# A change to a kernel

A Trainium2 kernel in raw Bass. Each change is traced through the code before it is run; then its result is given, and at the end why.

## The inputs

The reference program's inputs, by name, type and shape:

~~~text
x: float32 [6250, 256]
src: int32 [100000]
dst: int32 [100000]
edge_weight: float32 [100000]
L0_mix_Wqkv: float32 [768, 256]
L0_mix_bqkv: float32 [768]
L0_mix_Wproj: float32 [256, 256]
L0_mix_bproj: float32 [256]
L0_mix_temperature: float32 [1, 8, 1, 1]
L0_ffn_gate_w: float32 [256, 16]
L0_ffn_gate_b: float32 [16]
L0_ffn_w1: float32 [16, 256, 512]
L0_ffn_b1: float32 [16, 512]
L0_ffn_w2: float32 [16, 512, 256]
L0_ffn_b2: float32 [16, 256]
L0_ffn_gamma: float32 [256]
L0_ffn_beta: float32 [256]
~~~

## The kernel

This version passes the check below. Parts that the changes do not touch are left out, as marked.

~~~python
from contextlib import ExitStack
import concourse.bass as bass
from concourse import mybir
ALU = mybir.AluOpType
ACT = mybir.ActivationFunctionType
AX = mybir.AxisListType
F32 = mybir.dt.float32
I32 = mybir.dt.int32
BF16 = mybir.dt.bfloat16
U32 = mybir.dt.uint32
P = 128
N = 6250
E = 100000
C = 256
H, D = 8, 32
X = 16
F = 512
FC = F // P
NT = 50
NP = NT * P
EB = 8
GB = 12
NBK = 49
CT = 16
# ... lines 25 to 31 stand in the diff
SPREAD = (N - P) // (P - 1)
assert SPREAD * (P - 1) + P - 1 < N
CW = CT * P + P
WID = NBK * CT
TG = 112
NTG = WID // TG
assert TG * NTG == WID and TG % CT == 0
BEND = [7, 14, 21, 28, 35, 42, 47, 49]
OHA = 6
CAP = (ET + 4) * P
LW = DUMMY + NBK * CAP
BIG = 16384
DW = 48
# ... lines 45 to 51 stand in the diff
assert EP % 2 == 0 and 2 * EP <= NB * EB and 2 * EP * P >= E + NBK * (P - 1)
# ... lines 53 to 59 stand in the diff
EPS_LN = 1e-5
U = 5
NU = NT // U
R = NP + P
ZW = C + 4
FT = 113
FTL = FT + 4
assert FT >= (2 * NK * P + X * (P - 1)) // P and FT % 4 == 1
ZR = X * R + 20 * P
def unit_tiles(u):
    return min(U, NK - u * U)
def width(b):
    return min(QB, NK - QB * b)
def batch_of(c):
    return sum(c >= end for end in BEND)
def first_edge(z):
    if z >= 2 * NQB:
        return EP
    if z >= 2 * (NQB - 1):
        left = EP - QP - sum(PERS) * (NQB - 1)
        return EP - left + (z % 2) * (left // 2)
    return QP + sum(PERS) * (z // 2) + PERS[0] * (z % 2)
GAPS = 7
def gap_edges(z):
    first, n = first_edge(z), first_edge(z + 1) - first_edge(z)
    cut = [first + -(-i * n // GAPS) for i in range(GAPS + 1)]
    return [range(cut[i], cut[i + 1]) for i in range(GAPS)]
def finish_edges(i):
    return range(KP + sum(FINS[:i]), KP + sum(FINS[:i + 1]))
def pair_order():
    order = [("edge", e) for e in range(QP)]
    for z in range(2 * NQB):
        for i, gap in enumerate(gap_edges(z)):
            if i < 2 and z and z % 2 == 0:
                order.append(("proj", QB * (z // 2 - 1) + 2 * i))
            order += [("edge", e) for e in gap]
    order.append(("proj", NK - 1))
    return {what: i for i, what in enumerate(order)}
ORDER = pair_order()
PAIRS = len(ORDER)
def sums(what, i):
    if what == "proj":
        return min(2, NK - i)
    return 1 if i < PAIRED else 2
def program(nc, x, srcT, dstT, wT, wqkvT, bqkv, wprojT, bproj, temp, gate_w, gate_b, w1, b1T, w2, b2,
            gamma, beta, out):
    with ExitStack() as ctx:
        def sb(name, shape, dt=F32):
            return ctx.enter_context(nc.sbuf_tensor(name, shape, dt))
        def sem(name):
            return ctx.enter_context(nc.semaphore(name))
        def sems(name, n):
            return [sem(f"{name}{i}") for i in range(n)]
        ds = bass.ds
        def window(t, offset, dims):
            a = t
            return bass.AP(tensor=a.tensor, offset=a.offset + offset, ap=[list(a.ap[0])] + dims)
        xn_dram = nc.dram_tensor("xn_dram", [NK * P, C], F32).ap()
        rec_dram = nc.dram_tensor("rec_dram", [2 * LW, 1], I32).ap()
        sort_dram = nc.dram_tensor("sort_dram", [NCH * 2 * CW, 1], I32).ap()
        bkt_dram = nc.dram_tensor("bkt_dram", [NRB, 64], I32).ap()
# ... lines 121 to 144 left out
        idxy = [sb(f"idxy{k}", [P, 1], I32) for k in range(4)]
# ... lines 146 to 148 left out
        big = sb("big", [P, 2 * X * 1024])
        used = [0]
        def part(shape, dt=F32):
            n = 1
            for k in shape[1:]:
                n *= k
            a = big[:, used[0]:used[0] + n]
            used[0] += n
            if dt != F32:
                a = a.bitcast(dt)
            if len(shape) == 3:
                a = a.rearrange("p (a b) -> p a b", a=shape[1])
            if len(shape) == 4:
                a = a.rearrange("p (a b c) -> p a b c", a=shape[1], b=shape[2])
            return a
# ... lines 164 to 172 left out
        ssc = part([P, 2 * H])
        unsorted = big[:, used[0]:used[0] + 15 * P]
        assert 15 * P <= 3 * NB * EB
        dstA = part([P, NB * EB], I32)
        locA = part([P, NB * EB])
        wA = part([P, NB * EB])
        iotaP = part([P, P])
        either = used[0]
        wqkv = part([P, 2, 3 * C])
        bqkv_b = part([P, 2 * C])
        scratch0 = used[0]
        qkvb = part([P, 2 * C])
        sq = part([P, 2 * C])
        ss = part([P, 2 * H])
        nrm = part([P, 2 * H])
        rn = part([P, 2 * H])
        kd = [part([P, H, DW]) for _ in range(2)]
        KX = 1 + 2 * P
        kx = [part([P, 2, KX]) for _ in range(2)]
        vb = [part([P, C]) for _ in range(2)]
        kk0 = part([P, H, 16, D])
        over = used[0]
        used[0] = either
        fin = [part([P, 512]) for _ in range(2)]
        ling = [part([P, 386]) for _ in range(2)]
        selT = part([P, 4, P])
        m2T = [part([P, 4, P]) for _ in range(2)]
        m16 = [part([P, P]) for _ in range(2)]
        linT = [part([P, P]) for _ in range(2)]
        gram = [part([P, P]) for _ in range(2)]
        gvec = [part([P, 1]) for _ in range(2)]
        cvec = [part([P, 1]) for _ in range(2)]
        qfree = used[0]
        used[0] = either
        dterm = part([P, 512])
        rden = part([P, 512])
        qT = [part([P, 512]) for _ in range(2)]
        assert used[0] <= either + 2308
        used[0] = qfree
        sqq = [part([P, 512]) for _ in range(2)]
        assert used[0] <= over - 4096
        used[0] = over
        oT0 = [part([P, 512]) for _ in range(2)]
        late0 = used[0]
        wdA = part([P, 2 * EB, P])
        wd = [wdA[:, k, :] for k in range(2 * EB)]
        gx = [part([P, C]) for k in range(GB)]
        ROW0 = 2 * X * 1024 - NK * C
        assert used[0] <= ROW0, used[0]
        rows = big[:, ROW0:].rearrange("p (t c) -> p t c", t=NK)
        used[0] = late0
        rg = [part([P, P]) for _ in range(NRB)]
        assert used[0] <= ROW0
        win = [unsorted[:, P * k:P * (k + 1)] for k in range(14)]
        tailz = unsorted[:, 14 * P:15 * P]
        used[0] = scratch0
        wE = part([P, ET])
        bktB = part([P, ET // 2], BF16)
        packed = part([P, ET])
        iotaB = part([P, WID // 2], BF16).rearrange("p (b t) -> p b t", t=CT)
        Bm = [part([P, WID // 2], BF16).rearrange("p (b t) -> p b t", t=CT) for _ in range(2)]
        tri = part([P, WID // 2], BF16)
        bsel = part([P, NTG * NBK], BF16).rearrange("p (g m) -> p g m", g=NTG)
        onesB = part([P, P // 2], BF16)
        rankB = part([P, P // 2], BF16)
        ttS = [part([P, 4], BF16) for _ in range(2)]
        fold4 = part([P, 32])
        rawI = part([P, CT], I32)
        pkI = part([P, 2, CT], I32)
        pkF = [part([P, 2, CT]) for _ in range(2)]
        iotaC = part([P, CT])
        hit = part([P, CT, CT])
        lw = [part([P, CT, 2, CT]) for _ in range(2)]
        ohs0 = part([P, CT * P])
        ohs = [ohs0.rearrange("p (t s) -> p t s", t=CT), None]
        perm4 = [part([P, P]) for _ in range(2)]
        permC = [part([P, P]) for _ in range(2)]
        ntab = [part([P, 7, 2 * NBK]) for _ in range(2)]
        tab0 = used[0]
        cupI = part([P, 7, NBK], I32)
        ncolI = part([P, 7, NBK], I32)
        cend = part([P, 7, NBK])
        cbeg = part([P, 7, NBK])
        usel = part([P, 7, NBK])
        vsel = part([P, 7, NBK])
        msel = part([P, 7, NBK])
        reset = part([P, 7, NBK])
        brun = part([P, 8, NBK])
        offs = part([P, 2, 7])
        jsel = part([P, NBK])
        fsel = part([P, NBK])
        bbase = part([P, NBK])
        fcupI = part([P, NBK], I32)
        fncolI = part([P, ENT], I32)
        fend = part([P, ENT])
        fbeg = part([P, ENT])
        frow = part([P, ENT])
        late13 = part([P, NRB])
        off = part([P, 1])
        pidx = part([P, 1])
        hi64 = part([P, 1])
        wordo = part([P, 1])
        colp = part([P, 1])
        colp128 = part([P, 1])
        colw = part([P, 1])
        tailw = part([P, 1])
        gbase = part([P, 7])
        p16I = part([P, 1], I32)
        p16 = part([P, 1])
        pidxI = part([P, 1], I32)
        pm32 = part([P, 1])
        colj = part([P, NRB])
        rowj = part([P, NRB])
        row13 = part([P, NRB])
        bk13 = part([P, NRB])
        rpk = part([P, 2, 64], I32)
        assert used[0] <= ROW0, used[0]
        bk13I = sb("bk13I", [P, NRB], I32)
# ... lines 291 to 297 stand in the diff
        dstI = part([P, ET], I32)
        bktI = part([P, ET], I32)
        locI = part([P, ET], I32)
        assert used[0] <= ROW0
        iotaBf = ohs0[:, 0:WID].rearrange("p (b t) -> p b t", t=CT)
        rankF = ohs0[:, 784:784 + P]
        triF = ohs0[:, 912:912 + TG]
        selR = ohs0[:, 1024:1536].rearrange("p (s i) -> p s i", s=16)
        selI = ohs0[:, 1536:2048].rearrange("p (s i) -> p s i", s=16)
        w1s = big[:, 0:X * 1024].rearrange("p (e c f) -> p e c f", e=X, c=2)
        w2s = big[:, X * 1024:2 * X * 1024].rearrange("p (e c f) -> p e c f", e=X, c=FC)
        mid = sb("mid", [P, 5128])
        zero = mid[:, 0:U * C]
        ohs[1] = mid[:, 1280:1280 + CT * P].rearrange("p (t s) -> p t s", t=CT)
        sel13b = mid[:, 1280:1280 + NRB * ENT].rearrange("p (g b) -> p g b", g=NRB)
        wrapF = mid[:, 3328:3840].rearrange("p (s i) -> p s i", s=16)
        bselI = mid[:, 3840:3840 + NTG * NBK].rearrange("p (g b) -> p g b", g=NTG)
        kk = [kk0, mid[:, 0:4096].rearrange("p (h s d) -> p h s d", h=H, s=16)]
        xT = [mid[:, 4096 + C * k:4096 + C * (k + 1)].rearrange("p (c n) -> p c n", c=2) for k in range(2)]
        oT = [oT0, [mid[:, 4096 + 512 * k:4608 + 512 * k] for k in range(2)]]
        feat = [[kk[k].rearrange("p h s d -> p (h s d)")[:, 512 * h:512 * (h + 1)] for h in range(4)] for k in range(2)]
        zt5 = [mid[:, o:o + U * ZW].rearrange("p (u c) -> p u c", u=U) for o in (2528, 3828, 0)]
        pad0 = mid[:, 4200:4200 + ZW]
        spread = big[:, ROW0 + 44 * C:ROW0 + 48 * C].bitcast(I32)
        late = sb("late", [P, 912])
        zT = [late[:, 2 * P * k:2 * P * (k + 1)].rearrange("p (c n) -> p c n", c=2) for k in range(2)]
        tileB = late[0:1, 0:NB * EB].bitcast(I32)
        lg = sb("lg", [P, U, X])
        m8 = sb("m8", [P, U, 8])
        i8 = sb("i8", [P, U, 8], U32)
        idf = sb("idf", [P, U, 2])
        ranks = late[:, 512:912].rearrange("p (k n) -> p k n", k=5)
        oh = [ranks[:, k, :].rearrange("p (u e) -> p u e", u=U) for k in range(2)]
        cc, rk, pk = (ranks[:, k, :].rearrange("p (u e) -> p u e", u=U) for k in (2, 3, 4))
        csum = sb("csum", [P, X])
        posf = sb("posf", [P, U, 2])
        idxz = [sb(f"idxz{k}", [P, U, 2], I32) for k in range(3)]
        padrow = mid[:, 2264:2264 + ZW]
        zt = [mid[:, ZW * k:ZW * (k + 1)] for k in range(2)]
        b2t = [mid[:, 520 + 256 * k:776 + 256 * k] for k in range(2)]
        w1c = [mid[:, 1032 + 1024 * k:2056 + 1024 * k].rearrange("p (c f) -> p c f", c=2) for k in range(2)]
        hT = [mid[:, 3080 + 512 * k:3592 + 512 * k].rearrange("p (c n) -> p c n", c=FC) for k in range(2)]
        yo = [mid[:, 4104 + 256 * k:4360 + 256 * k] for k in range(4)]
        cntR = sb("cntR", [P, X])
        ntl = lg[:, 0, :]
        endt = lg[:, 1, :]
# ... lines 344 to 350 left out
        rowI = late[0:1, 512:512 + FTL].bitcast(I32)
        expI = late[0:1, 512 + FTL:512 + 2 * FTL].bitcast(I32)
        etau = late[:, 512 + 2 * FTL:512 + 3 * FTL]
        tailI = sb("tailI", [1, X], I32)
        zc = [big[:, U * C * u:U * C * (u + 1)].rearrange("p (u c) -> p u c", u=U) for u in range(NU)]
        z1 = [big[:, U * C * (NU + u):U * C * (NU + u + 1)].rearrange("p (u c) -> p u c", u=U) for u in range(NU)]
        gamma_b = big[:, 2 * U * C * NU:2 * U * C * NU + C]
        bank = [ctx.enter_context(nc.psum_tensor(f"bank{k}", [P, 512], F32)) for k in range(4)]
        bqk = ctx.enter_context(nc.psum_tensor("bqk", [P, 1024], F32))
        b67 = ctx.enter_context(nc.psum_tensor("b67", [P, 1024], F32))
        b6, b7 = b67[:, 0:512], b67[:, 512:1024]
        ps_xT = bqk[:, 0:C]
        ps_pair = [b6, b7]
        ps_rank = [bqk[:, 0:WID], b67[:, 0:WID]]
        ps_tt = bank[2][0:TG, 0:NTG]
        ps_tot = bank[3][:, 0:2 * NBK]
        ps_perm = bank[0][:, 0:P]
        ps_fold = bank[1][0:32, 0:P]
        ps_rec = [(b6, b7)[k][:, 0:P] for k in range(2)]
        ps_bp = bank[2][:, 0:C]
        ps_Y = bqk[:, 0:512]
        ps_X = bqk[:, 512:1024]
        ps_zT = [b6[:, 0:C], b7[:, 0:C]]
        ps_lg = [bank[0][:, 0:U * X], bank[3][:, 0:U * X]]
        ps_rk = bank[1][:, 0:U * X]
        ps_cnt = bank[2][:, 0:X]
        ps_hT = [bank[2], bank[3]]
        ps_y2 = [bqk[:, 0:C], bqk[:, 512:512 + C]]
        s_const = sem("s_const")
        s_cload = sem("s_cload")
        s_zz = sem("s_zz")
        s_rz = sem("s_rz")
        s_bp = sem("s_bp")
        s_bpe = sem("s_bpe")
        s_accb = sem("s_accb")
        s_B = sem("s_B")
        s_tt = sem("s_tt")
        s_ttS = sem("s_ttS")
        s_rank = sem("s_rank")
        s_tot = sem("s_tot")
        s_totS = sem("s_totS")
        s_pos = sem("s_pos")
        s_pk = sem("s_pk")
        s_oha0 = sem("s_oha0")
        s_oha = sem("s_oha")
        s_lw = sem("s_lw")
        s_perm = sem("s_perm")
        s_perm4 = sem("s_perm4")
        s_fold = sem("s_fold")
        s_foldS = sem("s_foldS")
        s_sort = sems("s_sort", 2)
        s_idxs = sem("s_idxs")
        s_win = sems("s_win", 7)
        s_scat = sem("s_scat")
# ... lines 405 to 411 stand in the diff
        s_bktst = sem("s_bktst")
        s_bktld = sem("s_bktld")
        s_add = sem("s_add")
        s_off = sem("s_off")
        s_etab = sem("s_etab")
        s_zero = sem("s_zero")
        s_dve = sem("s_dve")
        s_act = sem("s_act")
        s_ask = sem("s_ask")
        s_xin = sems("s_xin", 2)
        s_xn = sem("s_xn")
        s_xnst = sem("s_xnst")
        s_d = sem("s_d")
        s_pair = sem("s_pair")
        s_gath = sems("s_gath", GB // 2)
        s_xTp = sem("s_xTp")
        s_xT = sem("s_xT")
        s_qkv = sem("s_qkv")
        s_bias = sem("s_bias")
        s_sq = sem("s_sq")
        s_kk = sem("s_kk")
        s_acc = sem("s_acc")
        s_mom = sem("s_mom")
        s_vb = sem("s_vb")
        s_qr = sem("s_qr")
        s_kx = sem("s_kx")
        s_kd = sem("s_kd")
        s_fin = sem("s_fin")
        s_finT = sem("s_finT")
        s_m2T = sem("s_m2T")
        s_corr = sem("s_corr")
        s_qT = sem("s_qT")
        s_qTc = sem("s_qTc")
        s_sel = sem("s_sel")
        s_feat = sem("s_feat")
        s_ym = sem("s_ym")
        s_R = sem("s_R")
        s_t = sem("s_t")
        s_den = sem("s_den")
        s_denr = sem("s_denr")
        s_o = sem("s_o")
        s_w = sem("s_w")
        s_gst = sem("s_gst")
        s_grt = sem("s_grt")
        s_gsc = sem("s_gsc")
        s_df = sem("s_df")
        s_ew = sem("s_ew")
        s_zst = sems("s_zst", 3)
# ... lines 460 to 468 left out
        s_zsc = sems("s_zsc", 3)
# ... lines 470 to 476 left out
        s_ztin = sems("s_ztin", 2)
        s_b2in = sems("s_b2in", 2)
# ... lines 479 to 487 left out
        s_ysc = sems("s_ysc", 4)
        s_xb = sem("s_xb")
        s_zl = sems("s_zl", NU // 2)
# ... lines 491 to 505 left out
        def _(sp):
# ... lines 507 to 516 left out
            sp.dma_start(rec_dram[LW:LW + DUMMY, :].rearrange("(p r) o -> p (r o)", p=P),
                         zero[:, 0:DUMMY // P].bitcast(I32)).then_inc(s_rz, 16)
            sp.dma_start(sort_dram.rearrange("(n r) o -> n (r o)", r=CW)[:, CT * P:CW], zero[0:2 * NCH, 0:P].bitcast(I32)
# ... lines 520 to 526 left out
            sp.dma_start(rec_dram[0:DUMMY, :].rearrange("(p r) o -> p (r o)", p=P), spread).then_inc(s_rz, 16)
            sp.dma_start(z_dram[X * R:, :].rearrange("(r p) c -> p r c", p=P),
                         pad0.unsqueeze(1).broadcast_to([P, 20, ZW])).then_inc(s_pz, 16)
            def store_sorted(c):
                sp.wait_ge(s_foldS, c + 1)
                sp.dma_start(sort_dram[c * 2 * CW:(c + 1) * 2 * CW, :].rearrange("(w r) o -> w (r o)", w=2)[:, 0:CT * P]
                             .rearrange("w (c s) -> w c s", c=CT),
                             permC[c % 2][0:32, :].bitcast(I32)).then_inc(s_sort[c % 2], 16)
# ... lines 535 to 539 left out
            for c in range(NCH):
# ... lines 541 to 582 left out
            def load_b2(t, k):
                ex = sp.value_load(expI[0:1, ds(t, 1)], min_val=0, max_val=X - 1)
                sp.dma_start(b2t[k], bass.AP(tensor=b2.tensor, offset=b2.offset + ex * C, ap=[[0, P], [1, C]])).then_inc(s_b2in[k], 16)
# ... lines 586 to 617 left out
        def _(pool):
# ... lines 619 to 639 left out
            done(pool.iota(colj, [[64, NRB]], base=0, channel_multiplier=1, allow_small_or_imprecise_dtypes=True))
            done(pool.memset(hi64, 0.0))
            done(pool.memset(triF, 1.0))
            done(pool.iota(iotaC, [[1, CT]], base=BIG // P, channel_multiplier=0, allow_small_or_imprecise_dtypes=True))
            done(pool.iota(bselI, [[-(TG // CT), NTG], [1, NBK]], base=0, channel_multiplier=0, allow_small_or_imprecise_dtypes=True))
            masked(ident[:], [[-1, P]], ALU.not_equal, 0, 1, 1.0)
            masked(upper[:], [[1, P]], ALU.is_gt, 0, -1, 0.0)
            masked(triF, [[1, TG]], ALU.is_gt, 0, -1, 0.0)
            masked(hi64, [[0, 1]], ALU.is_ge, 63, -1, 1.0)
            masked(blk, [[-D, 4], [0, D]], ALU.is_ge, 0, 1, 0.0)
            masked(blk, [[D, 4], [0, D]], ALU.is_ge, D - 1, -1, 0.0)
            masked(vmask, [[0, 1]], ALU.is_ge, N - 1 - (NK - 1) * P, -1, 0.0)
            done(pool.iota(selR, [[1, 16], [1, D]], base=1, channel_multiplier=0, allow_small_or_imprecise_dtypes=True))
            done(pool.iota(selI, [[0, 16], [1, D]], base=0, channel_multiplier=0, allow_small_or_imprecise_dtypes=True))
            done(pool.iota(pidxI, [[0, 1]], base=0, channel_multiplier=1))
            done(pool.iota(spread.rearrange("p (g r) -> p g r", r=P), [[0, DUMMY // (P * P)], [SPREAD * P, P]], base=0, channel_multiplier=P))
            done(pool.memset(pad0, 0.0))
            pool.wait_ge(s_const, n[0])
            done(pool.iota(pad0[:, C:C + 1], [[0, 1]], base=NP, channel_multiplier=1, allow_small_or_imprecise_dtypes=True))
            assert n[0] == NCONST
            pool.wait_ge(s_rz, 48)
            pool.wait_ge(s_B, 1)
            pool.iota(tailz[0:64, :].bitcast(I32), [[SPREAD * P, P]], base=0, channel_multiplier=P).then_inc(s_tailm, 1)
            pool.memset(tailz[64:P, :], 0.0).then_inc(s_tailm, 1)
            pool.wait_ge(s_tailm, 2)
            first = 0
            for m, end in enumerate(BEND):
                k = m % 2
                pool.wait_ge(s_idxs, m + 1)
                for c in range(first, end):
                    pool.wait_ge(s_sort[c % 2], 16 * (c // 2 + 1))
                    if m >= 2:
                        pool.wait_ge(s_scat, 16 * BEND[m - 2])
                    pool.indirect_dma_start(out=win[7 * k + c - first].bitcast(I32), out_offset=None, in_=sort_dram,
                                            in_offset=bass.IndirectOffsetOnAxis(ap=idxg[k][:, c - first:c - first + 1], axis=0)
                                            ).then_inc(s_win[c - first], 16)
                if m == 0:
                    pool.wait_ge(s_bpe, 1)
                    pool.wait_ge(s_xn, NU)
                    for u in range(NU):
                        mine = acc[:, u * U:(u + 1) * U, :]
                        pool.tensor_tensor(mine, mine, bprojE.unsqueeze(1).broadcast_to([P, U, C]), ALU.add).then_inc(s_accb, 1)
                for c in range(first, end):
                    pool.wait_ge(s_win[c - first], 16 * (m + 1))
                    if c:
                        pool.wait_ge(s_scat, 16 * c)
                    pool.indirect_dma_start(out=rec_dram, in_=win[7 * k + c - first].bitcast(I32), in_offset=None,
                                            out_offset=bass.IndirectOffsetOnAxis(ap=idxs[k][:, c - first:c - first + 1], axis=0)
# ... lines 688 to 710 stand in the diff
                                        ).then_inc(s_gath[t // 2 % (GB // 2)], 16)
            def scatter_z(u, k):
                pool.wait_ge(s_idxz, u + 1)
                pool.sem_inc(s_here, 1)
                for j in range(unit_tiles(u)):
                    for m in range(2):
                        pool.indirect_dma_start(out=z_dram, in_=zt5[k][:, j, :], in_offset=None,
                                                out_offset=bass.IndirectOffsetOnAxis(ap=idxz[k][:, j, m:m + 1], axis=0)
                                                ).then_inc(s_zsc[k], 16)
            pool.wait_ge(s_gst, 1)
            pool.memset(padrow, 0.0).then_inc(s_dz, 1)
            pool.iota(thr, [[P, NT]], base=0, channel_multiplier=0, allow_small_or_imprecise_dtypes=True).then_inc(s_dz, 1)
            pool.iota(tau, [[1, FTL]], base=0, channel_multiplier=0, allow_small_or_imprecise_dtypes=True).then_inc(s_dz, 1)
            pool.wait_ge(s_dz, 3)
            pool.iota(padrow[:, C:C + 1], [[0, 1]], base=NP, channel_multiplier=1, allow_small_or_imprecise_dtypes=True).then_inc(s_dz, 1)
            for u in range(NU):
                scatter_z(u, u % 3)
            pool.wait_ge(s_gb, 16)
            for k in range(3):
                pool.wait_ge(s_zst[k], ZST[k])
            for t in range(FT):
                pool.wait_ge(f_ys, t + 1)
                if t >= 2:
                    pool.wait_ge(s_ysc[(t - 2) % 4], 16 * ((t - 2) // 4 + 1))
                pool.indirect_dma_start(out=sum_dram[t % 2], in_=yo[t % 4], in_offset=None,
                                        out_offset=bass.IndirectOffsetOnAxis(ap=idxy[t % 4][:, 0:1], axis=0),
                                        compute_op=ALU.add).then_inc(s_ysc[t % 4], 16)
                if 4 <= t < 4 + NK:
                    mine = acc[:, t - 4, :]
                    pool.tensor_tensor(mine, mine, beta_b[:], ALU.add).then_inc(s_xb, 1)
            pool.wait_ge(s_gb, 32)
            for u in range(NU):
                pool.wait_ge(s_fn, u + 1)
                n = unit_tiles(u)
                pool.tensor_tensor(zc[u][:, 0:n, :], zc[u][:, 0:n, :], gamma_b.unsqueeze(1).broadcast_to([P, n, C]), ALU.mult).then_inc(s_gm, 1)
        @block.scalar
        def _(act):
            act.dma_start(wqkv, wqkvT.rearrange("(c p) n -> p c n", p=P)).then_inc(s_cload, 16)
            act.dma_start(wproj, wprojT.rearrange("(c p) n -> p c n", p=P)).then_inc(s_cload, 16)
            act.dma_start(bqkv_b, bqkv[0:2 * C].partition_broadcast(P)).then_inc(s_cload, 16)
            act.dma_start(bvT, bqkv[2 * C:3 * C].rearrange("(c p) -> p c", p=P), allow_slow_non_contiguous=True).then_inc(s_cload, 16)
            act.dma_start(bproj_b, bproj.partition_broadcast(P)).then_inc(s_cload, 16)
            act.dma_start(temp_b, temp.partition_broadcast(P)).then_inc(s_cload, 16)
            act.dma_start(gb_b[:], gate_b.partition_broadcast(P)).then_inc(s_cload, 16)
            act.dma_start(gw[:], gate_w.rearrange("(c p) n -> p c n", p=P)).then_inc(s_cload, 16)
# ... lines 756 to 807 left out
            for c in range(NCH):
                if c:
                    sort_perm(c - 1)
                if c < NCH - 1:
                    sort_totals(c + 1)
                sort_slots(c)
                if c < NCH - 1:
# ... lines 815 to 821 left out
            sort_perm(NCH - 1)
            sort_fold(NCH - 1)
            def offsets(q):
                if 4 * q < 2 * EP:
                    if 4 * q >= 2 * EB:
                        act.wait_ge(s_pair, ORDER["edge", 2 * q - EB + 1] + 1)
                    act.wait_ge(s_recs, NRB)
# ... lines 829 to 833 left out
            def key_turn(s):
                k = s % 2
                if s >= SKIP:
                    offsets(2 * (s - SKIP) + 2)
# ... lines 838 to 845 left out
                if s >= SKIP:
                    offsets(2 * (s - SKIP) + 3)
# ... lines 848 to 853 left out
            for s in range(NK):
                if s == SKIP:
# ... lines 856 to 980 left out
        def _(v):
# ... lines 982 to 991 left out
            def link(ins):
                mark(ins)
                join()
            def loop(first, last, body):
                start = base[0] + n[0]
                per = body_steps[body]
                with v.Fori(first, last) as i:
                    base[0], n[0] = start + (i - first) * per, 0
                    body(i, False)
                    assert n[0] == per, n[0]
# ... lines 1002 to 1039 left out
            def places(m):
# ... lines 1041 to 1073 left out
                mark(v.scalar_tensor_tensor(out=usel[:, 0:w, :], in0=cbeg[:, 0:w, :], scalar=-float(P), in1=S_, op0=ALU.mult, op1=ALU.add))
                at = mark(v.scalar_tensor_tensor(out=vsel[:, 0:w, :], in0=cbeg[:, 0:w, :], scalar=-float(P), in1=brun[:, 0:w, :],
# ... lines 1076 to 1087 left out
                if m >= 2:
                    v.wait_ge(s_scat, 16 * BEND[m - 2])
                at = mark(v.scalar_tensor_tensor(out=idxg[k][:, 0:w], in0=offs[:, 0, 0:w], scalar=float(first * 2 * CW),
# ... lines 1091 to 1094 left out
            def sort_chunk(c):
# ... lines 1096 to 1099 left out
                if c + 2 < NCH:
# ... lines 1101 to 1125 left out
            def sort_setup():
# ... lines 1127 to 1132 left out
                mark(v.tensor_scalar(p16I, pidxI, 4, None, ALU.arith_shift_right))
                mark(v.tensor_scalar(fcupI[:, 0:1], pidxI, D - 1, None, ALU.bitwise_and))
                mark(v.scalar_tensor_tensor(out=rankB, in0=ident[:], scalar=float(BIG), in1=upper[:], op0=ALU.mult, op1=ALU.add))
                join()
                mark(v.tensor_copy(bktB, bktI))
                mark(v.scalar_tensor_tensor(out=packed, in0=dstI, scalar=float(P), in1=locI, op0=ALU.mult, op1=ALU.add))
                mark(v.tensor_copy(tri[:, 0:TG], triF))
                mark(v.tensor_copy(p16, p16I))
                mark(v.tensor_copy(pm32, fcupI[:, 0:1]))
                join()
                mark(v.tensor_scalar(bsel[:, :, 0:NBK], bselI, p16, None, ALU.is_equal))
                mark(v.tensor_scalar(bsel[:, :, NBK:2 * NBK], bselI, p16, None, ALU.is_gt))
                mark(v.tensor_scalar(fold4, iotaP[:, 0:32], pm32, None, ALU.is_equal))
                join()
                count(0)
                count(1)
                mark(v.tensor_scalar(brun[:, 0, :], iotaP[:, 0:NBK], float(CAP), float(DUMMY), ALU.mult, ALU.add))
                mark(v.tensor_scalar(bbase, iotaP[:, 0:NBK], float(CAP), float(DUMMY), ALU.mult, ALU.add))
                mark(v.tensor_scalar(wordo, hi64, float(LW), None, ALU.mult))
                mark(v.scalar_tensor_tensor(out=colp, in0=hi64, scalar=-64.0, in1=pidx, op0=ALU.mult, op1=ALU.add))
                mark(v.memset(reset, 1.0))
                mark(v.tensor_scalar(gbase, iotaP[:, 0:7], float(2 * CW), None, ALU.mult))
                mark(v.scalar_tensor_tensor(out=colj, in0=hi64.broadcast_to([P, NRB]), scalar=-64.0, in1=colj, op0=ALU.mult, op1=ALU.add))
                mark(v.tensor_scalar(wrapF, selR, float(D), -float(D), ALU.is_ge, ALU.mult))
                mark(v.tensor_scalar(selI, selI, pm32, None, ALU.is_equal))
                join()
                mark(v.memset(reset[:, :, 0:1], 0.0))
                mark(v.tensor_scalar(colp128, colp, float(P), None, ALU.mult))
                mark(v.scalar_tensor_tensor(out=colw, in0=colp, scalar=float(P), in1=wordo, op0=ALU.mult, op1=ALU.add))
                mark(v.scalar_tensor_tensor(out=gbase, in0=hi64.broadcast_to([P, 7]), scalar=float(CW), in1=gbase, op0=ALU.mult, op1=ALU.add))
                mark(v.tensor_scalar(tailw, colp, float(NBK), float(P), ALU.is_ge, ALU.mult))
                mark(v.scalar_tensor_tensor(out=rowj, in0=hi64.broadcast_to([P, NRB]), scalar=float(LW // P), in1=colj, op0=ALU.mult, op1=ALU.add))
                mark(v.tensor_tensor(wrapF, wrapF, selR, ALU.add))
                join()
                mark(v.tensor_tensor(tailw, tailw, colp, ALU.mult))
                mark(v.tensor_scalar(rowj, rowj, 128.0, None, ALU.add))
                mark(v.tensor_scalar(wrapF, wrapF, pm32, None, ALU.is_equal))
                v.wait_ge(s_bp, 1)
                v.tensor_tensor(bprojE, bproj_b, ps_bp, ALU.add).then_inc(s_bpe, 1)
                join()
                mark(v.tensor_tensor(tailw, tailw, wordo, ALU.add))
                mark(v.tensor_tensor(sel.rearrange("p g f -> p (g f)"), wrapF.rearrange("p s i -> p (s i)"),
                                     selI.rearrange("p s i -> p (s i)"), ALU.add))
                join()
            def sort_finish():
# ... lines 1178 to 1185 stand in the diff
                link(v.tensor_scalar(fncolI[:, once], fcupI, 1, None, ALU.bitwise_and))
                link(v.tensor_tensor(fncolI[:, twice], fcupI, fncolI[:, once], ALU.subtract))
                link(v.tensor_tensor_scan(fend, ones[:, 0:ENT], fncolI, 0.0, ALU.mult, ALU.add))
                link(v.tensor_tensor(fbeg, fend, fncolI, ALU.subtract))
                mark(v.scalar_tensor_tensor(out=frow[:, twice], in0=bbase, scalar=1.0 / P, in1=fbeg[:, twice], op0=ALU.mult, op1=ALU.subtract))
                link(v.scalar_tensor_tensor(out=frow[:, once], in0=bbase, scalar=1.0 / P, in1=fbeg[:, once], op0=ALU.mult, op1=ALU.subtract))
                link(v.tensor_tensor(frow[:, once], frow[:, once], fncolI[:, twice], ALU.add))
                mark(v.tensor_scalar(frow, frow, -128.0, None, ALU.add))
                wide = [P, NRB, ENT]
                v.wait_ge(s_perm, NCH)
                mark(v.tensor_tensor(sel13, fend.unsqueeze(1).broadcast_to(wide), colj.unsqueeze(2).broadcast_to(wide), ALU.is_gt))
                mark(v.tensor_tensor(sel13b, fbeg.unsqueeze(1).broadcast_to(wide), colj.unsqueeze(2).broadcast_to(wide), ALU.is_gt))
                join()
                mark(v.tensor_reduce(bk13, sel13, AX.X, ALU.add))
                link(v.tensor_tensor(sel13b, sel13, sel13b, ALU.subtract))
                link(v.tensor_tensor(sel13b, sel13b, frow.unsqueeze(1).broadcast_to(wide), ALU.mult))
                link(v.tensor_reduce(row13, sel13b, AX.X, ALU.add))
                v.tensor_tensor(idxr[:], row13, rowj, ALU.add).then_inc(s_idxr, 1)
                mark(v.tensor_scalar(late13, bk13, float(NBK), float(NBK), ALU.is_le, ALU.mult))
                link(v.tensor_scalar(bk13, bk13, -1.0, float(ENT), ALU.mult, ALU.add))
                v.tensor_tensor(bk13I[:], bk13, late13, ALU.subtract).then_inc(s_bkt, 1)
            def unpack():
                for g in range(NRB):
                    cols = slice(64 * g, 64 * (g + 1))
                    v.wait_ge(s_rect, g + 1)
                    mark(v.tensor_copy(wA[:, cols], ps_rec[g % 2][:, 64:P]))
                    link(v.tensor_copy(rpk[:, 0, :], ps_rec[g % 2][:, 0:64]))
                    mark(v.tensor_scalar(dstA[:, cols], rpk[:, 0, :], 7, None, ALU.arith_shift_right))
                    link(v.tensor_scalar(rpk[:, 1, :], rpk[:, 0, :], 127, None, ALU.bitwise_and))
                    v.tensor_copy(locA[:, cols], rpk[:, 1, :]).then_inc(s_recs, 1)
            def qrow(t):
                return flat(rows[:, ds(t, 1), :])
            def weights(q):
                if 4 * q < 2 * EP:
                    mine = wdA[:, 4 * q % (2 * EB):4 * q % (2 * EB) + 4, :]
                    v.wait_ge(s_off, 4 * (q + 1))
                    v.scalar_tensor_tensor(out=mine, in0=mine, scalar=0.0,
                                           in1=wA[:, 4 * q:4 * q + 4].unsqueeze(2).broadcast_to([P, 4, P]),
                                           op0=ALU.is_equal, op1=ALU.mult).then_inc(s_d, 1)
            def collect_edge(t):
                p = ORDER["edge", t // 2]
                for j in range(sums("edge", t // 2)):
                    bk = v.value_load(tileB[0:1, t + j:t + j + 1], min_val=0, max_val=NT - 1)
                    mine = flat(acc[:, ds(bk, 1), :])
                    if j == 0:
# ... lines 1231 to 1246 left out
            def key_turn(s):
                k = s % 2
                e = KE * (s - SKIP)
                def edges(a, b):
                    if s >= SKIP:
# ... lines 1252 to 1258 left out
                if s >= SKIP:
# ... lines 1260 to 1264 left out
                if s >= SKIP:
# ... lines 1266 to 1382 left out
            def gate_back(u):
# ... lines 1384 to 1407 left out
                mark(v.tensor_scalar(idcol[:], tokU[:], float(u * U * P), None, ALU.add))
# ... lines 1409 to 1449 left out
            for c in range(NCH):
# ... lines 1451 to 1456 left out
            for s in range(SKIP):
# ... lines 1458 to 1462 left out
            for s in range(SKIP, NK):
# ... lines 1464 to 1494 left out
            mark(v.tensor_scalar(expI, etau[0:1, :], float(X - 1), None, ALU.min))
            link(v.tensor_scalar(eregR, etau[0:1, :], float(R), None, ALU.mult))
            link(v.scalar_tensor_tensor(out=rowI, in0=stau, scalar=float(P), in1=eregR, op0=ALU.mult, op1=ALU.add))
# ... lines 1498 to 1546 left out
        def _(pe):
# ... lines 1548 to 1560 left out
                if c >= 2:
                    pe.wait_ge(s_pos, c - 1)
                for lo, hi in ((0, 512), (512, WID)):
                    pe.matmul(ps_rank[k][:, lo:hi], rankB, bm[:, lo:hi], start=True, stop=False, skip_group_check=True)
                pe.wait_ge(s_ttS, c + 1)
                for g in range(NTG):
                    held = ttS[k][0:TG, g:g + 1].broadcast_to([TG, P])
                    for lo, hi in ((TG * g, 512), (max(512, TG * g), WID)):
                        if lo < hi:
                            a = pe.matmul(ps_rank[k][:, lo:hi], held, tri[0:TG, lo - TG * g:hi - TG * g], start=False,
                                          stop=(g == NTG - 1), skip_group_check=True)
                a.then_inc(s_rank, 1)
                if c:
                    pe.wait_ge(s_totS, c)
                for g in range(NTG):
                    a = pe.matmul(ps_tot, ttS[k][0:TG, g:g + 1].broadcast_to([TG, P]), bsel[0:TG, g, :], start=(g == 0),
                                  stop=(g == NTG - 1))
                a.then_inc(s_tot, 1)
            def permute(c):
                k = c % 2
                pe.wait_ge(s_lw, c + 1)
                pe.wait_ge(s_oha, c + 1)
                if c:
                    pe.wait_ge(s_perm4, c)
                for t in range(CT):
                    a = pe.matmul(ps_perm[32 * (t % 4):32 * (t % 4 + 1), :], lw[k][:, t].rearrange("p w c -> p (w c)"),
                                  ohs[k][:, t, :], start=(t < 4), stop=(t >= CT - 4), skip_group_check=True)
                a.then_inc(s_perm, 1)
            def fold(c):
                pe.wait_ge(s_perm4, c + 1)
                if c:
                    pe.wait_ge(s_foldS, c)
                pe.matmul(ps_fold, fold4, perm4[c % 2], start=True, stop=True).then_inc(s_fold, 1)
            for c in range(2):
                a = pe.matmul(ps_bp, bvT[:, c:c + 1].broadcast_to([P, P]), wproj[:, c, :], start=(c == 0), stop=(c == 1))
            a.then_inc(s_bp, 1)
            pe.wait_ge(s_bpe, 1)
            totals(0)
            rank(0)
            for c in range(NCH):
                if c < NCH - 1:
                    totals(c + 1)
                    rank(c + 1)
                if c:
                    fold(c - 1)
                permute(c)
# ... lines 1607 to 1613 stand in the diff
            def open_pair(p):
                if p >= 2:
                    pe.wait_ge(s_add, ADDS[p - 1])
            def edge(e):
                p = ORDER["edge", e]
                open_pair(p)
                for j in range(2):
                    t = 2 * e + j
                    if e % 2 == 0 and j == 0:
                        pe.wait_ge(s_d, e // 2 + 1)
                    if j == 0:
                        pe.wait_ge(s_gath[e % (GB // 2)], 32 * (e // (GB // 2) + 1))
                    if e < PAIRED:
                        a = pe.matmul(ps_pair[p % 2][:, 0:C], wd[t % (2 * EB)], gx[t % GB], start=(j == 0), stop=(j == 1))
                    else:
                        a = pe.matmul(ps_pair[p % 2][:, C * j:C * (j + 1)], wd[t % (2 * EB)], gx[t % GB], start=True, stop=True)
                a.then_inc(s_pair, 1)
            def proj(i):
                p = ORDER["proj", i]
                b = i // QB
                pe.wait_ge(s_o, 2 * b + 2)
                open_pair(p)
                for j in range(min(2, NK - i)):
                    cols = slice(P * (i + j - QB * b), P * (i + j - QB * b + 1))
                    for c in range(2):
                        a = pe.matmul(ps_pair[p % 2][:, C * j:C * (j + 1)], oT[b % 2][c][:, cols], wproj[:, c, :],
                                      start=(c == 0), stop=(c == 1))
                a.then_inc(s_pair, 1)
            def moments(s, part_):
                k = s % 2
                if part_ == 0:
                    pe.wait_ge(s_kk, s + 1)
                    pe.wait_ge(s_vb, s + 1)
                    pe.wait_ge(s_kx, s + 1)
                if part_ < 2:
                    for j in range(4):
                        h = 4 * part_ + j
                        pe.matmul(bank[part_][D * j:D * (j + 1), :], vb[k][:, D * h:D * (h + 1)],
                                  kk[k][:, h].rearrange("p s i -> p (s i)"), start=(s == 0), stop=(s == NK - 1),
                                  skip_group_check=True)
                else:
                    for c in range(2):
                        pe.matmul(bank[2 + c][:, 0:KX], vb[k][:, P * c:P * (c + 1)], kx[k][:, c, :], start=(s == 0), stop=False,
                                  skip_group_check=True)
                        a = pe.matmul(bank[2 + c][:, KX:KX + 1 + P], kx[k][:, c, 1:1 + P], kx[k][:, c, 0:1 + P], start=False,
                                      stop=(s == NK - 1), skip_group_check=True)
# ... lines 1660 to 1674 left out
            def key_turn(s):
                def edges(a, b):
                    if s >= SKIP:
                        for i in range(a, b):
                            edge(KE * (s - SKIP) + i)
# ... lines 1680 to 1694 left out
            pe.wait_ge(s_pos, NCH)
            turn_xn(0)
            project_in(0)
            for s in range(SKIP):
                key_turn(s)
            turn_records()
            for s in range(SKIP, NK):
# ... lines 1702 to 1896 left out
~~~

## The check

Each version is built for the chip and then run in the instruction-level simulator with its race detector on. The run must end, and the outputs must be finite and agree with the reference within bounds. A version can fail by a data race, a semaphore race, a deadlock, NaN or inf, wrong values, a read of memory that it has not written, or a refusal by the build. The simulator fills memory that was never written with NaN and refuses most reads of bytes that still belong to an earlier tile.

## Change 1, to the kernel above

~~~diff
--- before.py
+++ after.py
@@ -25,7 +25,7 @@
 NCH = 49
 ET = NCH * CT
 assert ET * P >= E and NBK * P >= N
-NB = 112
+NB = 104
 NRB = NB * EB // 64
 assert NRB * 64 == NB * EB
 DUMMY = 1024 * P
@@ -45,7 +45,7 @@
 NK = NBK
 QB = 4
 NQB = (NK + QB - 1) // QB
-SKIP = 6
+SKIP = 4
 KE = 4
 KP = (NK - SKIP) * KE
 EP = 416
@@ -53,7 +53,7 @@
 PAIRED = (-(-E // P) - NBK + 1) // 2
 FINS = (4, 2, 2, 2)
 QP = KP + sum(FINS)
-PERS = (9, 10)
+PERS = (9, 9)
 ENT = 2 * NBK
 SCALE = float(D) ** 0.25
 EPS_N = 1e-12
@@ -291,7 +291,7 @@
         idxr = sb("idxr", [P, NRB], I32)
         idxg = [sb(f"idxg{k}", [P, 7], I32) for k in range(2)]
         idxs = [sb(f"idxs{k}", [P, 7], I32) for k in range(2)]
-        idxt = sb("idxt", [P, 2], I32)
+        idxt = sb("idxt", [P, 1], I32)
         sel13 = ohs0[:, 0:NRB * ENT].rearrange("p (g b) -> p g b", g=NRB)
         used[0] = late0
         srcI = part([P, ET], I32)
@@ -405,7 +405,7 @@
         s_tailm = sem("s_tailm")
         s_idxt = sem("s_idxt")
         s_idxr = sem("s_idxr")
-        s_rg = sems("s_rg", NRB // 2)
+        s_rg = sems("s_rg", (NRB + 1) // 2)
         s_rect = sem("s_rect")
         s_recs = sem("s_recs")
         s_bkt = sem("s_bkt")
@@ -688,23 +688,23 @@
                                             ).then_inc(s_scat, 16)
                 first = end
             pool.wait_ge(s_idxt, 1)
-            for m in range(2):
-                pool.wait_ge(s_scat, 16 * (NCH + m))
-                pool.indirect_dma_start(out=rec_dram, in_=tailz.bitcast(I32), in_offset=None,
-                                        out_offset=bass.IndirectOffsetOnAxis(ap=idxt[:, m:m + 1], axis=0)
-                                        ).then_inc(s_scat, 16)
+            pool.wait_ge(s_scat, 16 * NCH)
+            pool.indirect_dma_start(out=rec_dram, in_=tailz.bitcast(I32), in_offset=None,
+                                    out_offset=bass.IndirectOffsetOnAxis(ap=idxt[:, 0:1], axis=0)
+                                    ).then_inc(s_scat, 16)
             pool.wait_ge(s_idxr, 1)
-            pool.wait_ge(s_scat, 16 * (NCH + 2))
+            pool.wait_ge(s_scat, 16 * (NCH + 1))
             rec_rows = rec_dram.rearrange("(l r) o -> l (r o)", r=P)
             for g in range(NRB):
                 pool.indirect_dma_start(out=rg[g].bitcast(I32), out_offset=None, in_=rec_rows,
                                         in_offset=bass.IndirectOffsetOnAxis(ap=idxr[:, g:g + 1], axis=0)
                                         ).then_inc(s_rg[g // 2], 16)
-            pool.wait_ge(s_recs, NRB)
             pool.wait_ge(s_bktst, 16)
             pool.wait_ge(s_xnst, 16 * NU)
             for t in range(2 * EP):
-                if t >= GB:
+                if t % 64 == 0:
+                    pool.wait_ge(s_recs, t // 64 + 1)
+                if t >= GB and t % 2 == 0:
                     pool.wait_ge(s_pair, ORDER["edge", (t - GB) // 2] + 1)
                 pool.indirect_dma_start(out=gx[t % GB], out_offset=None, in_=xn_dram,
                                         in_offset=bass.IndirectOffsetOnAxis(ap=dstA[:, t:t + 1], axis=0)
@@ -1178,8 +1178,7 @@
                 last = brun[:, BEND[-1] - BEND[-2], :]
                 mark(v.scalar_tensor_tensor(out=jsel, in0=iotaP[:, 0:NBK], scalar=colp, in1=last, op0=ALU.is_equal, op1=ALU.mult, accum_out=off))
                 link(v.tensor_tensor(fsel, last, bbase, ALU.subtract))
-                link(v.tensor_tensor(idxt[:, 0:1], off, tailw, ALU.add))
-                v.tensor_scalar(idxt[:, 1:2], idxt[:, 0:1], float(P), None, ALU.add).then_inc(s_idxt, 1)
+                v.tensor_tensor(idxt[:], off, tailw, ALU.add).then_inc(s_idxt, 1)
                 twice, once = slice(0, NBK), slice(NBK, ENT)
                 link(v.tensor_scalar(fcupI, fsel, 127.0, None, ALU.add))
                 link(v.tensor_scalar(fcupI, fcupI, 7, None, ALU.arith_shift_right))
@@ -1607,7 +1606,7 @@
             fold(NCH - 1)
             def turn_records():
                 for g in range(NRB):
-                    pe.wait_ge(s_rg[g // 2], 32)
+                    pe.wait_ge(s_rg[g // 2], 16 * min(2, NRB - g // 2 * 2))
                     if g >= 2:
                         pe.wait_ge(s_recs, g - 1)
                     pe.transpose(ps_rec[g % 2], rg[g], ident[:]).then_inc(s_rect, 1)
~~~

### Trace

1. Hunks in order.
 - `NB` 112→104: alters NRB, `dstA/locA/wA`, `rg`, `colj/rowj/row13/bk13/late13`, `tileB`, `bkt_dram`, `sel13`.
 - `SKIP` 6→4 and `PERS` (9,9): alter the edge schedule, `KP`, `QP`, `ORDER`.
 - `idxt`: one column.
 - `s_rg`: (NRB+1)//2 semaphores.
 - Pool: one tail scatter, final `s_scat` wait at NCH+1. The wait `s_recs, NRB` ahead of the gathers becomes `t // 64 + 1` per 64 gathers, and the `s_pair` wait moves to even t.
 - Vector: a single `idxt` write, with one link gone.
 - PE: the `s_rg` threshold becomes `16 * min(2, NRB - g // 2 * 2)`.

2. Constants. NB*EB = 832, NRB = 13, and 13*64 = 832, so the assert holds. 2*EP = 832 <= 832. 832*128 = 106496 >= 100000 + 49*127 = 106223. 15*P = 1920 <= 3*832 = 2496. `tileB` takes 832 of 912 columns. `sel13` takes 13*98 = 1274 <= 2048, and `sel13b` ends at 1280+1274 = 2554 in `mid`. All fit.

3. Schedule. KP = 45*4 = 180 and QP = 190. NQB = 13. For z < 24, `first_edge` gives 190 + 18*(z//2) + 9*(z%2). At z = 24, left = 416-190-216 = 10, so the result is 406, which meets 190+18*12 = 406. z = 25 gives 411 and z = 26 gives 416. Key turns cover edges 0..179, `finish_edges` 180..189, and the gaps 190..415. Each edge appears once. PAIRED = (782-49+1)//2 = 367 is unchanged.

4. Does one tail scatter leave garbage in the records read? A bucket starts at a multiple of 128 (`DUMMY + b*CAP`) and reads fcup = ceil(fsel/128) columns, split into `twice` and `once`. The last word read is therefore less than off+128. `tailz` has P = 128 words per partition, written from off, which covers that remainder. Columns beyond every bucket get row13 = 0 and read row colj+128, from 128 to 959, inside the 1024 dummy rows. Partitions with colp >= 49 write dummy rows 49..63. The second tail was not needed for these reads.

5. `idxt` ordering: `off` comes from the marked instruction before `link(v.tensor_tensor(fsel...))`, whose join covers both. `idxt[:]` is [P,1] from two [P,1] operands, and `s_idxt` rises once. The next link reads `fsel`, already joined, so nothing that remains depends on the removed join. The scatter waits `s_scat >= 16*49` and the record gathers wait 16*50; the increments are 49 windows plus one tail, so both are reachable. Uses of `s_scat` in omitted lines are not visible.

6. `s_rg`: seven semaphores. g = 0,1 bring s_rg[0] to 32; g = 10,11 bring s_rg[5] to 32; g = 12 brings s_rg[6] to 16, and PE waits 16*min(2, 1) = 16. This closes exactly.

7. `s_pair` on even t: t = 12 and 13 both need edge 0, and t = 831 shares with 830. The single pool queue passes the even wait before issuing the odd gather. Nothing is lost.

8. The `s_recs` wait, for the index operand: t = 0 waits 1, t = 64 waits 2, t = 768..831 waits 13. Unpack g writes dstA columns 64g..64g+63 and joins through the link before the copy that increments `s_recs`. So the indices of `dstA[:, t:t + 1]` are ready.

9. The old wait for all unpacks also held back the first writes to `gx`. Which unpack buffers lie under `gx`? Offsets from scratch0, in fp32 columns: qkvb 512, sq 512, ss/nrm/rn 48 → 1072; kd 768 → 1840; kx 1028 → 2868; vb 512 → 3380; kk0 4096 → 7476 = over. oT0 1024 → late0 = 8500. wdA 16*128 = 2048 → 10548. gx 12*256 → 13620. So gx[k] starts at 10548+256k, and gx[10] = 13108..13364.

10. `rg` occupies 8500..8500+13*128 = 10164, under wdA only. The wdA writer waits `act.wait_ge(s_recs, NRB)`. No conflict between `rg` and `gx`.

11. Sort layout from scratch0. wE 784, bktB 1176, packed 1960, iotaB 2352, Bm 3136, tri 3528, bsel 3871, onesB 3935, rankB 3999, ttS 4007, fold4 4039, rawI 4055, pkI 4087, pkF 4151, iotaC 4167, hit 4423, lw 5447, ohs0 7495, perm4 7751, permC 8007, ntab 9379. Then eight 343-wide tables: cupI, ncolI, cend, cbeg, usel, vsel, msel, reset → 12123. brun 12515, offs 12529, jsel/fsel/bbase/fcupI 12725, fncolI/fend/fbeg/frow 13117, late13 13130. off through tailw (eight) 13138, gbase 13145, p16I/p16/pidxI/pm32 13149, colj/rowj/row13/bk13 4*13 → 13201. rpk is 2*64 = 128 wide: 13201..13329.

12. rpk thus lies wholly inside gx[10]. Vector uses it in every unpack: `link(v.tensor_copy(rpk[:, 0, :], ...))`, then the shift, the and, and `v.tensor_copy(locA[:, cols], rpk[:, 1, :])`, for g = 0..12. Pool at t = 10 has passed only `s_recs >= 1`, `s_bktst >= 16` and `s_xnst >= 16*NU`; t < GB, so there is no `s_pair` wait. Its DMA writes 13108..13364 on all partitions.

13. Does anything else order them? `s_bktst` follows `s_bkt`, which Vector raises in `sort_finish`. `s_xnst` counts stores of xn. Neither depends on unpack g >= 1. In the other direction, unpack waits only `s_rect, g + 1`, and the transposes wait `s_rg` and `s_recs, g - 1`; none of these waits for `s_gath`. The next pool wait, `s_recs >= 2`, is at t = 64, after gx[10] has been written. The gather for t = 10 and the rpk accesses of unpack 1..12 are unordered. The same DMA could turn packed records into xn values, or Vector could overwrite gathered rows.

14. The remaining tables under gx have their last uses in `sort_finish` or earlier; among them row13/rowj are read before `s_idxr`, and bk13/late13 before `s_bkt`, whose bucket store pool awaits. Only rpk stays live.

15. Weighing: the arithmetic, tail and semaphore counts close. The relaxed `s_recs` wait exposes a write/write and write/read overlap between gx[10] and rpk that no printed wait orders. The race detector should meet it at the start of the edge gathers, before any output could be compared, so a data race is forecast.

Verdict before the run: it fails with a data race (chance of passing: 4 in 100).

### Result

The version failed with a data race.

~~~text
RaceCondition: Single-core race (core 0)
WRITE(big) without proper synchronization with prior op READ(big) which is DVE instruction #879, but this WRITE is only synchronized with DVE instructions through #870. The current op is SDMA packets on SWDGE queue 0 (qPoolDynamic) engines 0,1,2,3,4,5,6,7,8,9,10,11,12,13,14,15 (#122 on engine 0).
Prior Instruction I-11810 : DVE TensorScalarPtr out=[dt.int32@big_set+19644:[[32768, 128], [1, 64]]] in=[dt.int32@big_set+19580:[[32768, 128], [1, 64]], 127] op0=AluOpType.bitwise_and reverse0=False op1=AluOpType.bypass reverse1=False apply_transpose=False is_tensor_scalar_addr=False is_scalar_tensor_tensor=False is_tensor_tensor_scan=False negate_second_output=False  update:S[s_dve]++1
Current Instruction I-1225 :  PL DMACopy out=[dt.float32@big_set+19487:[[32768, 128], [1, 256]]] in=[dt.float32@xn_dram_set:[[256, 6272], [1, 256]], dt.int32@big_set+1717:[[32768, 128], [1, 1]], R[Pool_last_index_1223]] queue=qPoolDynamic mode=Copy oob_is_err=True cce_op=AluOpType.bypass single_packet=False ant_dge_precooked=False  update:S[s_gath5]+=16
~~~

## Trying a fix

Step 12 found it. I-11810, DVE #879, is unpack's bitwise_and: it reads `rpk[:, 0, :]` at big+19580 and writes 19644. I-1225 on `s_gath5` fills `gx[10]`, from 19487, with only DVE #870 covered. `rpk` needs a home outside `gx`; the tail of `wdA` past `rg` qualifies.

~~~diff
--- before.py
+++ after.py
@@ -223,5 +223,6 @@
         used[0] = late0
         rg = [part([P, P]) for _ in range(NRB)]
-        assert used[0] <= ROW0
+        rpk = part([P, 2, 64], I32)
+        assert used[0] <= late0 + 2 * EB * P
         win = [unsorted[:, P * k:P * (k + 1)] for k in range(14)]
         tailz = unsorted[:, 14 * P:15 * P]
@@ -286,5 +287,4 @@
         row13 = part([P, NRB])
         bk13 = part([P, NRB])
-        rpk = part([P, 2, 64], I32)
         assert used[0] <= ROW0, used[0]
         bk13I = sb("bk13I", [P, NRB], I32)
~~~

`rpk` moves to late0+1664..1792, inside the 2048 columns of `wdA`, past `rg` and below `gx`. The act wait `s_recs, NRB` precedes `wdA` writes, and unpack joins its reads before `s_recs` rises. The new home overlaps `cend` and `bktI`, whose printed uses are earlier Vector work, so the new risk is small. The relaxed Pool wait stays. Left-out lines shaped by `SKIP` or `PERS` could still hide a second fault. Chance of passing: 85 in 100.

The patched version passed the check.

The run confirms that the move ends the race; the patched version was not run on a chip. The patch cures the fault with no added order and keeps the relaxed wait; it costs 128 spare columns past `rg`. "unpack joins its reads before `s_recs` rises" is false of the last read: the `locA` copy that raises `s_recs` makes it. The new home also rests on left-out lines: no use of `cend` is printed, nor the write of `bktI`. Only the passing run bears out that these are ordered before `rpk`. A Pool wait for all unpacks at t = 10 would also order the pair, but it would take back the relaxed wait for gathers 10 and 11.

## Why change 1 failed

The rule broken comes from the message and the Trainium skill's architecture page: engines run independently and only semaphores order them. In the passing kernel the wait for all NRB unpacks came before any gather, and that protected the overlap.

A chip could be harmed: the DMA may overwrite records between the copy and the shift or and, giving wrong `dstA` or `locA`, or Vector may spoil gathered rows (not run).

The trace in hindsight. The forecast was right. Steps 9 to 12 decided it, with the part of step 13 that finds no wait between the gather for t = 10 and the later unpacks. Their offsets count from scratch0, which is 6379.

Step 13 is false in "The next pool wait, `s_recs >= 2`, is at t = 64". The next is the `s_pair` wait at t = 12. Edge 0 needs `s_d`, behind it `s_off`, and `act.wait_ge(s_recs, NRB)`, so that wait covers all unpacks. Only t = 0 to 11 are exposed, and t = 10 still falls there.

Steps 13 and 14 lean on left-out lines for the bucket and xn stores. The message confirms that these did not order the pair. The tail, `s_rg` and schedule closures agree with the patched version, which leaves them alone and passes.

To carry over. When a wait for all passes of a stage is relaxed to a wait for fewer of them, add up the addresses of every scratch buffer the later passes still use, and compare them with the buffers that the released instructions read or write. An overlap in which either side writes needs another order or another address.
